# A change to a kernel

A Trainium2 kernel in raw Bass. Each change is traced through the code before it is run; then its result is given, and at the end why.

## The inputs

From the reference program:

~~~python
kernel_name = 'mk_early_fusion_d1_tok_img768_r4_19c204'
~~~

The reference program's inputs, by name, type and shape:

~~~text
x: float32 [16, 3, 96, 96]
txt: float32 [16, 77, 192]
L0_tok_proj_w: float32 [192, 768]
L0_tok_proj_b: float32 [192]
L0_attn_w_qkv: float32 [192, 576]
L0_attn_b_qkv: float32 [576]
L0_attn_scale: float32 [12]
L0_attn_w_proj: float32 [192, 192]
L0_attn_b_proj: float32 [192]
L0_ffn_posembed: float32 [16, 192]
L0_ffn_pos_w: float32 [192, 192]
L0_ffn_pos_b: float32 [192]
L0_ffn_gate_w: float32 [192, 192]
L0_ffn_gate_b: float32 [192]
L0_ffn_eg_w: float32 [16, 96, 192]
L0_ffn_eu_w: float32 [16, 96, 192]
L0_ffn_ed_w: float32 [16, 192, 192]
L0_ffn_sg_w: float32 [192, 384]
L0_ffn_su_w: float32 [192, 384]
L0_ffn_sd_w: float32 [384, 192]
L0_ffn_ln_g: float32 [192]
L0_ffn_ln_b: float32 [192]
L0_ffn_m1_w: float32 [192, 192]
L0_ffn_m1_b: float32 [192]
L0_ffn_m2_w: float32 [192, 192]
L0_ffn_m2_b: float32 [192]
~~~

## The kernel

This version passes the check below. Parts that the changes do not touch are left out, as marked.

~~~python
from contextlib import ExitStack
import concourse.bass as bass
from concourse import mybir
F32 = mybir.dt.float32
BF16 = mybir.dt.bfloat16
U16 = mybir.dt.uint16
U8 = mybir.dt.uint8
ALU = mybir.AluOpType
ACT = mybir.ActivationFunctionType
AX_X = mybir.AxisListType.X
IMAGES, CHANNELS, SIDE, PATCH = 16, 3, 96, 16
PATCHES = (SIDE // PATCH) ** 2
TEXT = 77
TOK = PATCHES + TEXT
TOKENS = IMAGES * TOK
PDIM = CHANNELS * PATCH * PATCH
PCH = PDIM // 128
D = 192
HALF = D // 2
HEADS, DH = 12, 16
HG = HEADS // 4
EXPERTS = 16
TOP = D // 2
ROUNDS = TOP // 8
SHARED = 2 * D
GRP = 4
BPT = EXPERTS // GRP
COLS = GRP * TOP
TILE = 128
OCT = 16
PER = TILE // OCT
LO, HI = 16, D // 16
STEP = 120
# ... lines 34 to 36 left out
LOW_P = 32
# ... lines 38 to 40 left out
EPS1, EPS2 = 1e-5, 1e-6
def build(nc, patches, txt, w_patch, b_patch, w_qk, scale, w_v, w_o, pos_t, w_pos, w_gate, b_gate, w_shared,
          w_sdown, w_exp, w_down, w_m1, w_m2, cols, ident_in, place_in, code_in, mask_in, out):
    tok_d = nc.dram_tensor("tok_d", [TOKENS, D], F32, kind="Internal").ap()
    norm_d = nc.dram_tensor("norm_d", [TOKENS, D], F32, kind="Internal").ap()
    normt_d = nc.dram_tensor("normt_d", [HALF, 2, TOKENS], F32, kind="Internal").ap()
    digit_d = nc.dram_tensor("digit_d", [2, 2, 2, TILE, COLS], BF16, kind="Internal").ap()
    with ExitStack() as ctx:
        def sb(name, shape, dt=F32):
            return ctx.enter_context(nc.sbuf_tensor(name, shape, dt))
        def sem(name):
            return ctx.enter_context(nc.semaphore(name))
        ident = sb("ident", [128, 128])
        wgate = sb("wgate", [HALF + 1, 2, EXPERTS, D])
        wshared = sb("wshared", [HALF, 2, 4, D])
        wsdown = sb("wsdown", [HALF, 4, D])
        wexp = sb("wexp", [TOP, EXPERTS, 2 * D])
        wdown = sb("wdown", [HALF, EXPERTS, 2, D])
        wm1 = sb("wm1", [HALF, 2, D])
        wm2 = sb("wm2", [HALF + 1, 2, D])
        colv = sb("colv", [HALF, 8])
        place = sb("place", [128, 16 + 128])
# ... lines 63 to 80 stand in the diff
        def sem(name):
# ... lines 82 to 91 stand in the diff
        pe_row = sb("pe_row", [EXPERTS, D])
        pe_col = sb("pe_col", [HALF, 2, EXPERTS])
        pstat = sb("pstat", [EXPERTS, 4])
        mask = sb("mask", [TOK, 4, TOK])
# ... lines 96 to 112 stand in the diff
        bst = sb("bst", [TOK, 6])
        mv = sb("mv", [TOK, 2])
        bst2 = sb("bst2", [TOK, 6])
        mv2 = sb("mv2", [TOK, 2])
        ve = sb("ve", [TOK, 2])
        rstd = sb("rstd", [TOK, 2])
        nmax = sb("nmax", [TOK, HEADS])
        rsum = sb("rsum", [TOK, HEADS])
        rinv = sb("rinv", [TOK, HEADS])
        early_in = sem("early_in")
        zeroed = sem("zeroed")
# ... lines 124 to 216 stand in the diff
                                 accum_out=pstat[:, 1:2]).then_inc(setup_act, 1)
# ... lines 218 to 253 stand in the diff
                wqk[:, :, 0:HG, :].rearrange("p k c (h d) -> p k (c h) d", h=4),
                wqk[:, :, 0:HG, :].rearrange("p k c (h d) -> p k (c h) d", h=4),
                bass.AP(tensor=scl[:].tensor, offset=scl[:].offset,
                        ap=[list(scl[:].ap[0]), [0, 2], [1, HEADS], [0, 32]]), ALU.mult).then_inc(setup_vec, 1)
            dve.wait_ge(setup_pe, 1)
            nc.vector.tensor_reduce(pstat[:, 0:1], ps[0:EXPERTS, 0, 0:D], AX_X, ALU.max, negate=True).then_inc(setup_vec, 1)
            dve.wait_ge(setup_act, 3)
# ... lines 261 to 309 stand in the diff
            for k in range(2):
# ... lines 311 to 317 stand in the diff
                                           ident[0:EXPERTS, 0:EXPERTS])
# ... lines 319 to 385 stand in the diff
PREPARE = 9
MISC_B, LOOK_B, XG_B, GU_B, Y_B, CODE_B = 0, 1, 3, 4, 5, 6
def units_of(m):
    first = [(0, None, 0), (1, None, 1)] if m == 0 else []
    return first + [(2 + GRP * m + j, GRP * m + j, None) for j in range(GRP)]
def unit_spots(m):
    n = len(units_of(m))
    return [3 + 3 * j for j in range(n)] if n == 4 else [2 + 2 * j for j in range(n)]
def gate_spots():
    return {3: (0, 0), 6: (0, 1), 11: (1, 0), 14: (1, 1)}
def experts(nc, sb, sem, tok_d, norm_d, normt_d, digit_d, out, ident, wgate, wshared, wsdown, wexp, wdown,
            wm1, wm2, colv, place, powers, codef, ps):
# ... lines 398 to 402 left out
    rows = sb("rows", [128, 2, OCT, COLS], BF16)
# ... lines 404 to 446 left out
    scaled, weighted, x_turned, xwt_ready = sem("scaled"), sem("weighted"), sem("x_turned"), sem("xwt_ready")
# ... lines 448 to 458 left out
    def steady(eng):
        eng.sem_inc(passed, 1)
    def slots(eng, slot):
        slot(0, 0, False)
        slot(0, 1, True)
        slot(0, 2, True)
        with eng.Fori(0, TILES - 2) as t:
            slot(t, 3, True)
            for g in range(3):
                slot(t + 1, g, True)
        slot(TILES - 2, 3, True)
        for g in range(BPT):
            slot(TILES - 1, g, True)
# ... lines 472 to 479 left out
    with nc.Block() as block:
        @block.sync
        def _(sp):
            def load_gate(t):
                sp.dma_start(nt_gate[0:HALF, :, :], normt_d[:, :, bass.ds(t * STEP, TILE)]).then_inc(nt_gate_in, 16)
                for j in range(PER):
                    src = norm_d[bass.ds(t * STEP + j * OCT, OCT), :].rearrange("o (hi lo) -> hi o lo", lo=LO)
                    sp.dma_start(hr[HI * j:HI * (j + 1), :, :], src).then_inc(hr_in, 16)
            def load_mlp(t):
                sp.dma_start(nt_mlp[:], normt_d[:, :, bass.ds(t * STEP, TILE)]).then_inc(nt_mlp_in, 16)
# ... lines 490 to 503 left out
            def slot(t, g, mlp):
                n, par = t * BPT + g, g % 2
                if g == 1 and not last_tile(t):
                    sp.wait_ge(gated, 2 * BPT * t + 2 * BPT)
                    steady(sp)
                    sp.wait_ge(split, t + 1)
                    steady(sp)
                    load_gate(t + 1)
                sp.wait_ge(coded, n + 1)
                steady(sp)
                sp.dma_start(digit_d[par].rearrange("a k p c -> p a k c"), dcode[:, par]).then_inc(digits_out, 16)
                sp.wait_ge(digits_out, 16 * n + 16)
                steady(sp)
                if not isinstance(n, int) or n >= 2:
                    sp.wait_ge(code_done, OCT * n - OCT)
                    steady(sp)
                for a in range(2):
                    sp.dma_start(rows[LOW_P * a:LOW_P * a + 2 * PER, par, :, :],
                                 digit_d[par, a].rearrange("k (t o) c -> (k t) o c", o=OCT)).then_inc(rows_in, 16)
                if g == 0 and mlp:
                    build_table(t, 1)
                if g == 2 and not last_tile(t):
                    sp.wait_ge(gate_up, UNITS * t + 2)
                    steady(sp)
                    load_mlp(t + 1)
                if g == 3:
                    sp.wait_ge(fin_ready, t)
                    steady(sp)
                    sp.dma_start(resid[:], tok_d[bass.ds(t * STEP, TILE), :]).then_inc(resid_in, 16)
                    if not last_tile(t):
                        build_table(t + 1, 0)
# ... lines 535 to 537 left out
        def _(dve):
            nc.vector.memset(nt_gate[HALF:HALF + 1, :, :], 1.0).then_inc(b_ones, 1)
            nc.vector.memset(st1[HALF:HALF + 1, :, :], 2.0).then_inc(b_ones, 1)
            nc.vector.memset(rows[:], 1.0).then_inc(b_ones, 1)
            nc.vector.memset(table[:], 0.0).then_inc(b_ones, 1)
            def slot(t, g, mlp):
                n, par = t * BPT + g, g % 2
                for pair in range(2):
                    dve.wait_ge(keys_ready, 2 * n + pair + 1)
# ... lines 547 to 551 left out
                    for r in range(ROUNDS):
                        at = slice(8 * r, 8 * r + 8)
                        for x, e in enumerate(two):
                            if r:
                                dve.wait_ge(chain, done - 1 + x)
                            nc.vector.max(vals[:, par, e, at], keys[:, g, e, :]).then_inc(chain, 1)
                        done += 2
                        for x, e in enumerate(two):
                            dve.wait_ge(chain, done - 1 + x)
# ... lines 561 to 706 left out
        def _(pool):
# ... lines 708 to 738 left out
            def slot(t, g, mlp):
                n, par = t * BPT + g, g % 2
                m = (g - 1) % BPT
                tm = t if g else t - 1
                units = units_of(m) if mlp else []
                spots = unit_spots(m)
                pool.wait_ge(weights_ready, n + 1)
                nc.gpsimd.tensor_tensor(einv[:, par, :], esum[:, par, :], powers[:, 4:8], ALU.pow).then_inc(inverted, 1)
                for o in range(OCT):
                    pool.wait_ge(looked_out, OCT * n + o + 1)
                    if mlp or o >= 4:
                        pool.wait_ge(placed, OCT * n + o - 3)
                    nc.gpsimd.tensor_tensor(picked[:, o % 4, :], looked_s[:, o % 4, :], code[:, o % 4, 1, :],
                                            ALU.mult).then_inc(picked_ready, 1)
                    if o == PREPARE and not (last_tile(t) and g == BPT - 1):
                        square(n + 1, 1 - par)
                    for (u, e, half), spot in zip(units, spots):
                        if spot == o:
                            hide(tm, u)
                    if g == 3 and not last_tile(t) and o in (1, 3, 5, 7):
                        split_part(t + 1, o // 2)
                    if g == 2 and mlp and o in FINAL_POOL and not (isinstance(t, int) and t == 0):
                        final(t - 1, FINAL_POOL[o])
                pool.wait_ge(scaled, n + 1)
                if mlp:
                    pool.wait_ge(x_turned, n)
                nc.gpsimd.tensor_tensor(xw[:], xs[:], ew[:, par], ALU.mult).then_inc(weighted, 1)
            def final(t, step):
# ... lines 767 to 778 left out
                if step == 2:
# ... lines 780 to 782 left out
                    nc.gpsimd.tensor_tensor(st1[0:HALF], zt[:], st1[0:HALF], ALU.add).then_inc(st1_ready, 1)
                if step == 3:
# ... lines 785 to 788 left out
                    nc.gpsimd.tensor_tensor(fin[:], m2s[:], resid[:], ALU.add).then_inc(fin_ready, 1)
                    pool.wait_ge(fin_ready, t + 1)
                    rows_out = TILE if last_tile(t) else STEP
                    pool.dma_start(out[bass.ds(t * STEP, rows_out), :], fin[0:rows_out, :]).then_inc(out_done, 16)
# ... lines 793 to 801 left out
        def _(pe):
            def gate(t, g, pair):
# ... lines 804 to 810 left out
                ins.then_inc(gated, 1)
            def make_code(n, par, o, first):
# ... lines 813 to 817 left out
                ins.then_inc(code_done, 1)
# ... lines 819 to 822 left out
            def look(n, o, first):
# ... lines 824 to 829 left out
                ins.then_inc(looked, 1)
# ... lines 831 to 836 left out
            def turn_x(n, t, g):
# ... lines 838 to 843 left out
                ins.then_inc(x_turned, 1)
            def up(tm, u, e, half):
# ... lines 846 to 861 left out
                ins.then_inc(gate_up, 1)
            def down(tm, u, e, half):
# ... lines 864 to 870 left out
                ins.then_inc(downed, 1)
            def final(t, step):
                if step == 0:
# ... lines 874 to 876 left out
                    ins.then_inc(y_turned, 1)
                if step == 1:
                    pe.wait_ge(zt_ready, t + 1)
                    for c in range(2):
                        for k in range(2):
                            ins = nc.tensor.matmul(ps[0:HALF, MISC_B, (2 + c) * TILE:(3 + c) * TILE],
                                                   wm1[:, k, c * HALF:(c + 1) * HALF], zt[:, k, :], start=(k == 0), stop=(k == 1))
                    ins.then_inc(m1_done, 1)
                if step == 2:
                    pe.wait_ge(st1_ready, t + 1)
                    for k in range(2):
                        ins = nc.tensor.matmul(ps[:, MISC_B, 0:D], st1[0:HALF + k, k, :], wm2[0:HALF + k, k, :],
                                               start=(k == 0), stop=(k == 1))
                    ins.then_inc(m2_done, 1)
            def slot(t, g, mlp):
                n, par = t * BPT + g, g % 2
# ... lines 893 to 899 left out
                for o in range(OCT):
# ... lines 901 to 905 left out
                    if o + 2 < OCT:
                        make_code(n, par, o + 2, False)
                    if o >= 3:
                        put(n, o - 3, not mlp)
                    if o in gates:
                        gb, pair = gates[o]
                        if gb == g - 1 and pair == 0 and mlp:
                            pe.wait_ge(xwt_ready, n)
                        gate(t + 1, gb, pair)
# ... lines 915 to 919 left out
                    if g == 2 and o in FINAL_PE and not (isinstance(t, int) and t == 0):
                        final(t - 1, FINAL_PE[o])
                more = not (last_tile(t) and g == BPT - 1)
                if more:
                    first_codes(n + 1, 1 - par, 0)
                put(n, OCT - 3, False)
                put(n, OCT - 2, False)
                if more:
                    first_codes(n + 1, 1 - par, 1)
# ... lines 929 to 935 left out
            for g in range(BPT):
                for pair in range(2):
                    gate(0, g, pair)
            first_codes(0, 0, 0)
            first_codes(0, 0, 1)
            slots(pe, slot)
            tm = TILES - 1
            turn_x(TILES * BPT - 1, TILES - 1, 3)
            rest_units = units_of(BPT - 1)
            for j, (u, e, half) in enumerate(rest_units):
                up(tm, u, e, half)
                if j:
                    down(tm, *rest_units[j - 1])
            down(tm, *rest_units[-1])
            for step in range(3):
                final(tm, step)
def kernel(**inputs):
    import numpy as np
    import concourse.bacc as _bacc
    from concourse import mybir as _mybir
# ... lines 956 to 963 stand in the diff
        return a
    side = SIDE // PATCH
    patches = g["x"].reshape(IMAGES, CHANNELS, side, PATCH, side, PATCH).transpose(0, 1, 3, 5, 2, 4)
    patches = patches.reshape(IMAGES, PCH, 128, PATCHES).transpose(0, 2, 1, 3)
    w_patch = g["L0_tok_proj_w"].T.reshape(PCH, 128, D).transpose(1, 0, 2)
    wqkv, bqkv = g["L0_attn_w_qkv"], g["L0_attn_b_qkv"]
    w_pad = np.zeros((D, 2 * HG, 4, 32), f32)
# ... lines 971 to 977 stand in the diff
        cols[0:HALF, 2 * j:2 * j + 2] = g[name].reshape(2, HALF).T
    cols[:, 8] = -0.5
    cols[:, 12:16] = -1.0
    code = np.zeros((128, 2, 128), f32)
    for a, n in enumerate((HI, LO)):
        for c in range(PER * n):
            at = LOW_P * a + c // n
            code[at, a, c], code[at + PER, a, c], code[LOW_P * a + 2 * PER, a, c] = -1.0, 2.0 * (c % n), 1.0 - (c % n) ** 2
    place = (np.arange(16 + 128)[None, :] == OCT * (p[:, None] // LO) + OCT - 1).astype(f32)
    mask = np.zeros((TOK, 4, TOK), f32)
    mask[np.arange(1, TOK), :, np.arange(1, TOK)] = MASKED
# ... lines 989 to 996 stand in the diff
        w_sdown=g["L0_ffn_sd_w"].reshape(4, HALF, D).transpose(1, 0, 2),
        w_exp=np.concatenate([g["L0_ffn_eg_w"], g["L0_ffn_eu_w"]], axis=2).transpose(1, 0, 2),
        w_down=g["L0_ffn_ed_w"].reshape(EXPERTS, 2, HALF, D).transpose(2, 0, 1, 3),
        w_m1=halves(g["L0_ffn_m1_w"]), w_m2=halves(g["L0_ffn_m2_w"], g["L0_ffn_m2_b"]), cols=cols,
        ident_in=np.eye(128, dtype=f32), place_in=place, code_in=code, mask_in=mask)
    nc = _bacc.Bacc("TRN2", target_bir_lowering=False, num_devices=1)
    args, maps = {}, {}
    for name, a in arrays.items():
        a = np.ascontiguousarray(a)
        maps[f"in_{name}"] = a
        args[name] = nc.dram_tensor(f"in_{name}", a.shape, _mybir.dt.from_np(a.dtype), kind="ExternalInput").ap()
# ... lines 1008 to 1010 left out
    return r.results[0]["out_0"].reshape(IMAGES, TOK, D)
~~~

## The check

Each version is built for the chip and then run in the instruction-level simulator with its race detector on. The run must end, and the outputs must be finite and agree with the reference within bounds. A version can fail by a data race, a semaphore race, a deadlock, NaN or inf, wrong values, a read of memory that it has not written, or a refusal by the build. The simulator fills memory that was never written with NaN and refuses most reads of bytes that still belong to an earlier tile.

## Change 1, to the kernel above

~~~diff
--- before.py
+++ after.py
@@ -63,18 +63,16 @@
         powers = sb("powers", [128, 8])
         codef = sb("codef", [128, 2, 128])
         ps = ctx.enter_context(nc.psum_tensor("ps", [128, 8, 512], F32))
-        consts_in = sem("consts_in")
-        stored = sem("stored")
-        consts = [(ident, ident_in), (wshared, w_shared), (wsdown, w_sdown), (wexp, w_exp), (wdown, w_down),
-                  (wm1, w_m1), (wm2, w_m2), (colv, cols[0:HALF, 0:8]), (place, place_in),
-                  (powers, cols[:, 8:16]), (codef, code_in)]
-        CONSTS = 16 * len(consts)
+        late_in = sem("late_in")
+        late = [(wshared, w_shared), (wsdown, w_sdown), (wexp, w_exp), (wdown, w_down), (wm1, w_m1), (wm2, w_m2),
+                (colv, cols[0:HALF, 0:8]), (place, place_in), (codef, code_in)]
         attention(nc, patches, txt, w_patch, b_patch, w_qk, scale, w_v, w_o, pos_t, w_pos, w_gate, b_gate, mask_in,
-                  tok_d, norm_d, normt_d, ident, wgate, powers, ps, consts, consts_in, CONSTS, stored)
+                  tok_d, norm_d, normt_d, ident, wgate, powers, ps, late, late_in,
+                  [(ident, ident_in), (powers, cols[:, 8:16])])
         experts(nc, sb, sem, tok_d, norm_d, normt_d, digit_d, out, ident, wgate, wshared, wsdown, wexp, wdown,
                 wm1, wm2, colv, place, powers, codef, ps)
 def attention(nc, patches, txt, w_patch, b_patch, w_qk, scale, w_v, w_o, pos_t, w_pos, w_gate, b_gate, mask_in,
-              tok_d, norm_d, normt_d, ident, wgate, powers, ps, consts, consts_in, CONSTS, stored):
+              tok_d, norm_d, normt_d, ident, wgate, powers, ps, late, late_in, early_consts):
     with ExitStack() as ctx:
         def sb(name, shape, dt=F32):
             return ctx.enter_context(nc.sbuf_tensor(name, shape, dt))
@@ -82,10 +80,10 @@
             return ctx.enter_context(nc.semaphore(name))
         wpatch = sb("wpatch", [128, PCH, D])
         bpatch = sb("bpatch", [1, D])
-        wqk = sb("wqk", [HALF + 1, 2, 2 * HG, 128])
-        scl = sb("scl", [HALF + 1, HG, 4])
-        wv = sb("wv", [HALF + 1, 2, D])
-        wo = sb("wo", [HALF + 1, 2, D])
+        wqk = sb("wqk", [128, 2, 2 * HG, 128])
+        scl = sb("scl", [128, HG, 4])
+        wv = sb("wv", [128, 2, D])
+        wo = sb("wo", [128, 2, D])
         post = sb("post", [HALF + 1, 2, EXPERTS])
         wpos = sb("wpos", [HALF + 1, 2, D])
         gatew = sb("gatew", [HALF, 2, D])
@@ -96,17 +94,18 @@
         maskb = sb("maskb", [TOK, 4, TOK], BF16)
         identb = sb("identb", [128, 128], BF16)
         ones = sb("ones", [1, 128])
-        patch = sb("patch", [128, PCH, PATCHES])
-        h = sb("h", [TOK, D])
+        patch = sb("patch", [128, 2, PCH, PATCHES])
+        h = sb("h", [TOK, 2, D])
+        hkept = sb("hkept", [TOK, 2, D])
         xn = sb("xn", [TOK, D])
-        xt = sb("xt", [HALF + 1, 2, TOK])
+        xt = sb("xt", [128, 2, TOK])
         qt = sb("qt", [128, HG, TOK])
         kz = sb("kz", [128, HG, 4, TOK])
         v = sb("v", [TOK, D])
         prob = sb("prob", [TOK, HEADS, TOK])
         probt = sb("probt", [TOK, HEADS, TOK])
         o = sb("o", [TOK, D])
-        ot = sb("ot", [HALF + 1, 2, TOK])
+        ot = sb("ot", [128, 2, TOK])
         h2 = sb("h2", [TOK, D])
         hs = sb("hs", [TOK, D])
         hst = sb("hst", [HALF, 2, TOK])
@@ -124,93 +123,126 @@
         setup_pe = sem("setup_pe")
         setup_vec = sem("setup_vec")
         setup_act = sem("setup_act")
-        patch_in = sem("patch_in")
-        text_in = sem("text_in")
-        embedded = sem("embedded")
-        tokens_ready = sem("tokens_ready")
-        stats1 = sem("stats1")
-        var1 = sem("var1")
-        ve1 = sem("ve1")
-        rstd1 = sem("rstd1")
-        normed = sem("normed")
-        transposed = sem("transposed")
-        xt_ready = sem("xt_ready")
-        qkv_done = sem("qkv_done")
-        q_ready = sem("q_ready")
-        k_ready = sem("k_ready")
-        v_ready = sem("v_ready")
-        scored = sem("scored")
-        max_ready = sem("max_ready")
+        patch_in = (sem("even_patch_in"), sem("odd_patch_in"))
+        text_in = (sem("even_text_in"), sem("odd_text_in"))
+        embedded, tokens_ready, kept = sem("embedded"), sem("tokens_ready"), sem("kept")
+        stats1, var1, ve1, rstd1, normed = sem("stats1"), sem("var1"), sem("ve1"), sem("rstd1"), sem("normed")
+        x_turned, xt_ready = sem("x_turned"), sem("xt_ready")
+        q_done, q_ready = sem("q_done"), sem("q_ready")
+        k_done, k_ready = sem("k_done"), sem("k_ready")
+        v_done, v_ready = sem("v_done"), sem("v_ready")
+        scored, max_ready = sem("scored"), sem("max_ready")
         probs = sem("probs")
         probs_turned = sem("probs_turned")
-        turned_act = sem("turned_act")
-        turned_vec = sem("turned_vec")
-        mixed = sem("mixed")
-        rinv_ready = sem("rinv_ready")
-        o_ready = sem("o_ready")
-        ot_ready = sem("ot_ready")
-        projected = sem("projected")
-        h2_ready = sem("h2_ready")
-        stats2 = sem("stats2")
-        var2 = sem("var2")
-        ve2 = sem("ve2")
-        rstd2 = sem("rstd2")
-        hs_ready = sem("hs_ready")
-        hst_ready = sem("hst_ready")
-        tok_out = sem("tok_out")
-        norm_out = sem("norm_out")
-        normt_out = sem("normt_out")
-        early = [(wpatch, w_patch), (bpatch, b_patch), (wqk, w_qk), (scl, scale), (wv, w_v), (wo, w_o),
-                 (post, pos_t), (wpos, w_pos), (gatew, w_gate), (mask, mask_in),
-                 (wgate, b_gate)]
-        EARLY = 16 * (len(early))
+        turned_act, turned_vec = sem("turned_act"), sem("turned_vec")
+        mixed, rinv_ready, o_ready = sem("mixed"), sem("rinv_ready"), sem("o_ready")
+        o_turned, ot_ready = sem("o_turned"), sem("ot_ready")
+        projected, h2_ready = sem("projected"), sem("h2_ready")
+        stats2, var2, ve2, rstd2, hs_ready = sem("stats2"), sem("var2"), sem("ve2"), sem("rstd2"), sem("hs_ready")
+        hs_turned, hst_ready = sem("hs_turned"), sem("hst_ready")
+        tok_out, norm_out, normt_out = sem("tok_out"), sem("norm_out"), sem("normt_out")
         passed = sem("passed")
+        EMBED_B, Q_B, K_B, SCORE_B, OUT_B = 0, 1, 2, 3, 6
+        early = early_consts + [(wpatch, w_patch), (bpatch, b_patch), (wqk, w_qk), (scl, scale), (wv, w_v), (wo, w_o),
+                                (post, pos_t), (wpos, w_pos), (gatew, w_gate), (mask, mask_in), (wgate, b_gate)]
+        EARLY = 16 * len(early)
         def steady(eng):
             eng.sem_inc(passed, 1)
+        def slots(eng, slot):
+            slot(0, 0, 0, None, None)
+            slot(1, 1, 1, 0, None)
+            with eng.Fori(0, (IMAGES - 2) // 2) as pair:
+                for par in range(2):
+                    k = pair * 2 + 2 + par
+                    slot(k, par, k, k - 1, k - 2)
+            slot(IMAGES, 0, None, IMAGES - 1, IMAGES - 2)
+            slot(IMAGES + 1, 1, None, None, IMAGES - 1)
+        def loads(i, par):
+            return 8 * (i - par) + 16
+        def later(i):
+            return not (isinstance(i, int) and i == 0)
+        def turn_view(bank):
+            return ps[0:HALF, bank, 256:512].rearrange("p (k j) -> p k j", k=2)[:, :, 0:TOK]
+        def out_view(k=None):
+            return ps[0:HALF, OUT_B, 0:256].rearrange("p (k j) -> p k j", k=2)[:, :, 0:TOK]
+        def heads_view(bank):
+            return bank.rearrange("p (c j) -> p c j", c=HG)
+        def quad_view(c):
+            return ps[0:TOK, SCORE_B + c, 0:4 * TOK].rearrange("p (h j) -> p h j", h=4)
         block = ctx.enter_context(nc.Block())
         @block.sync
         def _(sp):
+            def load(a, par):
+                if not isinstance(a, int) or a >= 2:
+                    sp.wait_ge(embedded, a - 1)
+                    steady(sp)
+                sp.dma_start(patch[:, par], patches[a]).then_inc(patch_in[par], 16)
+                if not isinstance(a, int) or a >= 2:
+                    sp.wait_ge(kept, a - 1)
+                    steady(sp)
+                    sp.wait_ge(normed, a - 1)
+                    steady(sp)
+                sp.dma_start(h[PATCHES:TOK, par, :], txt[a]).then_inc(text_in[par], 16)
             for dst, src in early:
                 if dst is scl:
-                    sp.dma_start(scl[:], bass.AP(tensor=scale.tensor, offset=0, ap=[[0, HALF + 1], [4, HG], [1, 4]])).then_inc(early_in, 16)
+                    sp.dma_start(scl[:], bass.AP(tensor=scale.tensor, offset=0, ap=[[0, 128], [4, HG], [1, 4]])).then_inc(early_in, 16)
                 elif dst is wgate:
                     sp.dma_start(wgate[HALF:HALF + 1, 1, :, :],
                                  bass.AP(tensor=b_gate.tensor, offset=0, ap=[[0, 1], [0, EXPERTS], [1, D]])).then_inc(early_in, 16)
                 else:
                     sp.dma_start(dst[:], src).then_inc(early_in, 16)
-            for dst, src in consts:
-                sp.dma_start(dst[:], src).then_inc(consts_in, 16)
-            with sp.Fori(0, IMAGES) as i:
-                sp.wait_ge(embedded, i)
-                sp.dma_start(patch[:], patches[i]).then_inc(patch_in, 16)
-                sp.wait_ge(h2_ready, i)
-                sp.dma_start(h[PATCHES:TOK, :], txt[i]).then_inc(text_in, 16)
-                sp.wait_ge(h2_ready, i + 1)
-                sp.dma_start(tok_d[bass.ds(i * TOK, TOK), :], h2[:]).then_inc(tok_out, 16)
-                sp.wait_ge(hs_ready, i + 1)
-                sp.dma_start(norm_d[bass.ds(i * TOK, TOK), :], hs[:]).then_inc(norm_out, 16)
-                sp.wait_ge(hst_ready, i + 1)
-                steady(sp)
-                sp.dma_start(normt_d[:, :, bass.ds(i * TOK, TOK)], hst[:]).then_inc(normt_out, 16)
+            load(0, 0)
+            for dst, src in late:
+                sp.dma_start(dst[:], src).then_inc(late_in, 16)
+            def slot(k, par, a, b, c):
+                if a is not None and not (isinstance(a, int) and a == IMAGES - 1):
+                    load(a + 1, 1 - par)
+                if c is not None:
+                    sp.wait_ge(h2_ready, c + 1)
+                    steady(sp)
+                    sp.dma_start(tok_d[bass.ds(c * TOK, TOK), :], h2[:]).then_inc(tok_out, 16)
+                    sp.wait_ge(hs_ready, c + 1)
+                    steady(sp)
+                    sp.dma_start(norm_d[bass.ds(c * TOK, TOK), :], hs[:]).then_inc(norm_out, 16)
+                    sp.wait_ge(hst_ready, c + 1)
+                    steady(sp)
+                    sp.dma_start(normt_d[:, :, bass.ds(c * TOK, TOK)], hst[:]).then_inc(normt_out, 16)
+            slot(0, 0, 0, None, None)
+            slot(1, 1, 1, 0, None)
+            with sp.Fori(0, (IMAGES - 4) // 2) as pair:
+                for par in range(2):
+                    k = pair * 2 + 2 + par
+                    slot(k, par, k, k - 1, k - 2)
+            for k in range(IMAGES - 2, IMAGES + 2):
+                slot(k, k % 2, k if k < IMAGES else None, k - 1, k - 2)
             sp.wait_ge(tok_out, 16 * IMAGES)
             sp.wait_ge(norm_out, 16 * IMAGES)
             sp.wait_ge(normt_out, 16 * IMAGES)
+            sp.wait_ge(late_in, 16 * len(late))
         @block.gpsimd
         def _(pool):
             nc.gpsimd.memset(kz[:], 0.0).then_inc(zeroed, 1)
-            pool.wait_ge(consts_in, CONSTS)
-            with pool.Fori(0, IMAGES) as i:
-                for n, (var, ready, done, eps, m) in enumerate(((var1, ve1, rstd1, EPS1, mv), (var2, ve2, rstd2, EPS1, mv2))):
-                    pool.wait_ge(var, i + 1)
+            pool.wait_ge(early_in, EARLY)
+            def spread(i, n, var, ready, done, m):
+                pool.wait_ge(var, i + 1)
+                steady(pool)
+                nc.gpsimd.tensor_scalar(ve[:, n:n + 1], m[:, 1:2], 1.0, EPS1, ALU.mult, ALU.add).then_inc(ready, 1)
+                pool.wait_ge(ready, i + 1)
+                nc.gpsimd.tensor_tensor(rstd[:, n:n + 1], ve[:, n:n + 1], powers[0:TOK, 0:1], ALU.pow).then_inc(done, 1)
+            def slot(k, par, a, b, c):
+                if a is not None:
+                    spread(a, 0, var1, ve1, rstd1, mv)
+                if c is not None:
+                    spread(c, 1, var2, ve2, rstd2, mv2)
+                if a is not None:
+                    pool.wait_ge(normed, a + 1)
                     steady(pool)
-                    nc.gpsimd.tensor_scalar(ve[:, n:n + 1], m[:, 1:2], 1.0, eps, ALU.mult, ALU.add).then_inc(ready, 1)
-                    pool.wait_ge(ready, i + 1)
-                    nc.gpsimd.tensor_tensor(rstd[:, n:n + 1], ve[:, n:n + 1], powers[0:TOK, 0:1], ALU.pow).then_inc(done, 1)
+                    nc.gpsimd.tensor_copy(hkept[:, par, :], h[:, par, :]).then_inc(kept, 1)
+            slots(pool, slot)
         @block.scalar
         def _(act):
             act.wait_ge(early_in, EARLY)
             nc.scalar.activation(maskb[:], mask[:], ACT.Copy).then_inc(setup_act, 1)
-            act.wait_ge(consts_in, CONSTS)
             nc.scalar.activation(identb[:], ident[:], ACT.Copy).then_inc(setup_act, 1)
             act.wait_ge(setup_vec, 2)
             nc.scalar.activation(pe_row[:], ps[0:EXPERTS, 0, 0:D], ACT.Exp, bias=pstat[:, 0:1],
@@ -218,36 +250,45 @@
             act.wait_ge(setup_pe, 2)
             nc.scalar.activation(pe_col[:], ps[0:HALF, 1, 0:2 * EXPERTS].rearrange("p (c e) -> p c e", c=2),
                                  ACT.Copy).then_inc(setup_act, 1)
-            with act.Fori(0, IMAGES) as i:
-                act.wait_ge(embedded, i + 1)
-                act.wait_ge(h2_ready, i)
-                nc.scalar.activation(h[0:PATCHES, :], ps[0:PATCHES, 0, 0:D], ACT.Copy).then_inc(tokens_ready, 1)
-                act.wait_ge(transposed, 3 * i + 1)
-                nc.scalar.activation(xt[0:HALF, :, :], turn_view(ps), ACT.Copy).then_inc(xt_ready, 1)
-                act.wait_ge(qkv_done, 3 * i + 2)
-                for j in range(2):
-                    nc.scalar.activation(kz[32 * j:32 * j + 32, :, j, :], heads_view(ps[32 * j:32 * j + 32, 3, 0:HG * TOK]),
-                                         ACT.Copy).then_inc(k_ready, 1)
-                act.wait_ge(qkv_done, 3 * i + 3)
-                nc.scalar.activation(v[:], ps[0:TOK, 4, 0:D], ACT.Copy).then_inc(v_ready, 1)
-                act.wait_ge(max_ready, i + 1)
-                for hd in range(HEADS):
-                    ins = nc.scalar.activation(prob[:, hd, :], ps[0:TOK, 5 + hd // 4, (hd % 4) * TOK:(hd % 4 + 1) * TOK],
-                                               ACT.Exp, bias=nmax[:, hd:hd + 1], accum_out=rsum[:, hd:hd + 1])
-                    if hd % 4 == 3:
-                        ins.then_inc(probs, 1)
-                for c in (0, 2):
-                    act.wait_ge(probs_turned, 3 * i + c + 1)
-                    nc.scalar.activation(probt[:, 4 * c:4 * c + 4, :], quad_view(ps, 2 + c), ACT.Copy).then_inc(turned_act, 1)
-                act.wait_ge(transposed, 3 * i + 2)
-                nc.scalar.activation(ot[0:HALF, :, :], turn_view(ps), ACT.Copy).then_inc(ot_ready, 1)
-                act.wait_ge(transposed, 3 * i + 3)
-                act.wait_ge(normt_out, 16 * i)
-                nc.scalar.activation(hst[:], turn_view(ps), ACT.Copy).then_inc(hst_ready, 1)
+            def slot(k, par, a, b, c):
+                if a is not None:
+                    act.wait_ge(embedded, a + 1)
+                    if not isinstance(a, int) or a >= 2:
+                        act.wait_ge(kept, a - 1)
+                        act.wait_ge(normed, a - 1)
+                    nc.scalar.activation(h[0:PATCHES, par, :], ps[0:PATCHES, EMBED_B, 0:D], ACT.Copy).then_inc(tokens_ready, 1)
+                if c is not None:
+                    act.wait_ge(o_turned, c + 1)
+                    nc.scalar.activation(ot[0:HALF, :, :], out_view(), ACT.Copy).then_inc(ot_ready, 1)
+                if a is not None:
+                    act.wait_ge(x_turned, a + 1)
+                    nc.scalar.activation(xt[0:HALF, :, :], turn_view(EMBED_B), ACT.Copy).then_inc(xt_ready, 1)
+                if b is not None:
+                    act.wait_ge(max_ready, b + 1)
+                    for hd in range(HEADS):
+                        ins = nc.scalar.activation(prob[:, hd, :],
+                                                   ps[0:TOK, SCORE_B + hd // 4, (hd % 4) * TOK:(hd % 4 + 1) * TOK],
+                                                   ACT.Exp, bias=nmax[:, hd:hd + 1], accum_out=rsum[:, hd:hd + 1])
+                        if hd % 4 == 3:
+                            ins.then_inc(probs, 1)
+                if c is not None:
+                    act.wait_ge(hs_turned, c + 1)
+                    if later(c):
+                        act.wait_ge(normt_out, 16 * c)
+                    nc.scalar.activation(hst[:], out_view(), ACT.Copy).then_inc(hst_ready, 1)
+                if b is not None:
+                    act.wait_ge(probs_turned, 3 * b + 3)
+                    nc.scalar.activation(probt[:, 8:12, :], quad_view(2), ACT.Copy).then_inc(turned_act, 1)
+                if a is not None:
+                    act.wait_ge(v_done, a + 1)
+                    if b is not None:
+                        act.wait_ge(mixed, b + 1)
+                    nc.scalar.activation(v[:], ps[0:TOK, EMBED_B, 0:D], ACT.Copy).then_inc(v_ready, 1)
+            slots(act, slot)
         @block.vector
         def _(dve):
-            nc.vector.memset(xt[HALF:HALF + 1, :, :], 1.0).then_inc(zeroed, 1)
-            nc.vector.memset(ot[HALF:HALF + 1, :, :], 1.0).then_inc(zeroed, 1)
+            nc.vector.memset(xt[HALF:128, :, :], 1.0).then_inc(zeroed, 1)
+            nc.vector.memset(ot[HALF:128, :, :], 1.0).then_inc(zeroed, 1)
             nc.vector.memset(ones[:], 1.0).then_inc(zeroed, 1)
             dve.wait_ge(early_in, EARLY)
             nc.vector.tensor_tensor(
@@ -261,49 +302,63 @@
             nc.vector.reciprocal(pstat[:, 2:3], pstat[:, 1:2]).then_inc(setup_vec, 1)
             dve.wait_ge(setup_vec, 3)
             nc.vector.tensor_scalar(pe_row[:], pe_row[:], pstat[:, 2:3], None, ALU.mult).then_inc(setup_vec, 1)
+            def stats(i, src, bstats, m, counted, var):
+                nc.vector.bn_stats(bstats[:], src).then_inc(counted, 1)
+                dve.wait_ge(counted, i + 1)
+                steady(dve)
+                nc.vector.bn_aggr(m[:], bstats[:]).then_inc(var, 1)
+            def norm(i, src, m, done, n, dst, ready):
+                dve.wait_ge(done, i + 1)
+                nc.vector.tensor_scalar(dst[:], src, m[:, 0:1], rstd[:, n:n + 1], ALU.subtract, ALU.mult).then_inc(ready, 1)
+            def slot(k, par, a, b, c):
+                if a is not None:
+                    dve.wait_ge(tokens_ready, a + 1)
+                    dve.wait_ge(text_in[par], loads(a, par))
+                    stats(a, h[:, par, :], bst, mv, stats1, var1)
+                    norm(a, h[:, par, :], mv, rstd1, 0, xn, normed)
+                if b is not None:
+                    dve.wait_ge(scored, b + 1)
+                    nc.vector.tensor_reduce(nmax[:], ps[0:TOK, SCORE_B:SCORE_B + HG, 0:4 * TOK].rearrange("p c (h j) -> p c h j", h=4),
+                                            AX_X, ALU.max, negate=True).then_inc(max_ready, 1)
+                if c is not None:
+                    dve.wait_ge(projected, c + 1)
+                    dve.wait_ge(kept, c + 1)
+                    if later(c):
+                        dve.wait_ge(tok_out, 16 * c)
+                    nc.vector.tensor_tensor(h2[:], ps[0:TOK, OUT_B, 256:256 + D], hkept[:, par, :], ALU.add).then_inc(h2_ready, 1)
+                    dve.wait_ge(h2_ready, c + 1)
+                    stats(c, h2[:], bst2, mv2, stats2, var2)
+                if a is not None:
+                    dve.wait_ge(q_done, a + 1)
+                    nc.vector.tensor_copy(qt[:], ps[:, Q_B, 0:HG * TOK].rearrange("p (c j) -> p c j", c=HG)).then_inc(q_ready, 1)
+                if c is not None:
+                    if later(c):
+                        dve.wait_ge(norm_out, 16 * c)
+                    norm(c, h2[:], mv2, rstd2, 1, hs, hs_ready)
+                if a is not None:
+                    dve.wait_ge(k_done, a + 1)
+                    for j in range(4):
+                        ins = nc.vector.tensor_copy(kz[32 * j:32 * j + 32, :, j, :], heads_view(ps[32 * j:32 * j + 32, K_B, 0:HG * TOK]))
+                        ins.then_inc(k_ready, 1)
+                if b is not None:
+                    for c4 in range(2):
+                        dve.wait_ge(probs_turned, 3 * b + c4 + 1)
+                        nc.vector.tensor_copy(probt[:, 4 * c4:4 * c4 + 4, :], quad_view(c4)).then_inc(turned_vec, 1)
+                    dve.wait_ge(probs, 3 * b + 3)
+                    nc.vector.reciprocal(rinv[:], rsum[:]).then_inc(rinv_ready, 1)
+                    dve.wait_ge(rinv_ready, b + 1)
+                    dve.wait_ge(mixed, b + 1)
+                    nc.vector.tensor_tensor(o[:].rearrange("p (h d) -> p h d", h=HEADS),
+                                            ps[0:TOK, SCORE_B, 0:D].rearrange("p (h d) -> p h d", h=HEADS),
+                                            bass.AP(tensor=rinv[:].tensor, offset=rinv[:].offset,
+                                                    ap=[list(rinv[:].ap[0]), [1, HEADS], [0, DH]]),
+                                            ALU.mult).then_inc(o_ready, 1)
+            slots(dve, slot)
             dve.wait_ge(setup_act, 4)
             for e in range(EXPERTS):
                 for k in range(2):
                     nc.vector.tensor_scalar(wgate[0:HALF, k, e, :], gatew[:, k, :], pe_col[:, k, e:e + 1], None,
                                             ALU.mult).then_inc(setup_vec, 1)
-            with dve.Fori(0, IMAGES) as i:
-                def norm(src, bstats, m, stats, var, done, n, dst, ready):
-                    nc.vector.bn_stats(bstats[:], src[:]).then_inc(stats, 1)
-                    dve.wait_ge(stats, i + 1)
-                    steady(dve)
-                    nc.vector.bn_aggr(m[:], bstats[:]).then_inc(var, 1)
-                    dve.wait_ge(done, i + 1)
-                    nc.vector.tensor_scalar(dst[:], src[:], m[:, 0:1], rstd[:, n:n + 1], ALU.subtract,
-                                            ALU.mult).then_inc(ready, 1)
-                dve.wait_ge(tokens_ready, i + 1)
-                dve.wait_ge(text_in, 16 * i + 16)
-                norm(h, bst, mv, stats1, var1, rstd1, 0, xn, normed)
-                dve.wait_ge(qkv_done, 3 * i + 1)
-                nc.vector.tensor_copy(qt[:], ps[:, 2, 0:HG * TOK].rearrange("p (c j) -> p c j", c=HG)).then_inc(q_ready, 1)
-                dve.wait_ge(qkv_done, 3 * i + 2)
-                for j in range(2, 4):
-                    nc.vector.tensor_copy(kz[32 * j:32 * j + 32, :, j, :],
-                                          heads_view(ps[32 * j:32 * j + 32, 3, 0:HG * TOK])).then_inc(k_ready, 1)
-                dve.wait_ge(scored, i + 1)
-                nc.vector.tensor_reduce(nmax[:], ps[0:TOK, 5:8, 0:4 * TOK].rearrange("p c (h j) -> p c h j", h=4),
-                                        AX_X, ALU.max, negate=True).then_inc(max_ready, 1)
-                dve.wait_ge(probs_turned, 3 * i + 2)
-                nc.vector.tensor_copy(probt[:, 4:8, :], quad_view(ps, 3)).then_inc(turned_vec, 1)
-                dve.wait_ge(probs, 3 * i + 3)
-                nc.vector.reciprocal(rinv[:], rsum[:]).then_inc(rinv_ready, 1)
-                dve.wait_ge(rinv_ready, i + 1)
-                dve.wait_ge(mixed, i + 1)
-                nc.vector.tensor_tensor(o[:].rearrange("p (h d) -> p h d", h=HEADS),
-                                        ps[0:TOK, 0, 0:D].rearrange("p (h d) -> p h d", h=HEADS),
-                                        bass.AP(tensor=rinv[:].tensor, offset=rinv[:].offset,
-                                                ap=[list(rinv[:].ap[0]), [1, HEADS], [0, DH]]),
-                                        ALU.mult).then_inc(o_ready, 1)
-                dve.wait_ge(projected, i + 1)
-                dve.wait_ge(tok_out, 16 * i)
-                nc.vector.tensor_tensor(h2[:], ps[0:TOK, 0, 256:256 + D], h[:], ALU.add).then_inc(h2_ready, 1)
-                dve.wait_ge(h2_ready, i + 1)
-                dve.wait_ge(norm_out, 16 * i)
-                norm(h2, bst2, mv2, stats2, var2, rstd2, 1, hs, hs_ready)
         @block.tensor
         def _(pe):
             pe.wait_ge(early_in, EARLY)
@@ -311,7 +366,6 @@
                 last = nc.tensor.matmul(ps[0:EXPERTS, 0, 0:D], post[0:HALF + k, k, :], wpos[0:HALF + k, k, :],
                                         start=(k == 0), stop=(k == 1))
             last.then_inc(setup_pe, 1)
-            pe.wait_ge(consts_in, CONSTS)
             pe.wait_ge(setup_vec, 4)
             for k in range(2):
                 last = nc.tensor.transpose(ps[0:HALF, 1, EXPERTS * k:EXPERTS * (k + 1)], pe_row[:, HALF * k:HALF * (k + 1)],
@@ -319,67 +373,82 @@
             last.then_inc(setup_pe, 1)
             pe.wait_ge(setup_act, 4)
             pe.wait_ge(zeroed, 4)
-            with pe.Fori(0, IMAGES) as i:
-                def turn(src):
+            def turn(src, bank, at):
+                for k in range(2):
+                    last = nc.tensor.transpose(ps[0:HALF, bank, at + 128 * k:at + 128 * k + TOK], src[:, HALF * k:HALF * (k + 1)],
+                                               ident[0:TOK, 0:TOK])
+                return last
+            def turn_probs(b, c):
+                pe.wait_ge(probs, 3 * b + c + 1)
+                for j in range(4):
+                    last = nc.tensor.transpose(ps[0:TOK, SCORE_B + c, j * TOK:(j + 1) * TOK], prob[:, 4 * c + j, :],
+                                               ident[0:TOK, 0:TOK])
+                last.then_inc(probs_turned, 1)
+            def project_heads(w, bank, done):
+                for c in range(HG):
                     for k in range(2):
-                        last = nc.tensor.transpose(ps[0:HALF, 1, 128 * k:128 * k + TOK], src[:, HALF * k:HALF * (k + 1)],
-                                                   ident[0:TOK, 0:TOK])
-                    last.then_inc(transposed, 1)
-                pe.wait_ge(patch_in, 16 * i + 16)
-                pe.wait_ge(h2_ready, i)
-                for c in range(PCH):
-                    nc.tensor.matmul(ps[0:PATCHES, 0, 0:D], patch[:, c, :], wpatch[:, c, :], start=(c == 0), stop=False)
-                nc.tensor.matmul(ps[0:PATCHES, 0, 0:D], ones[0:1, 0:PATCHES], bpatch[:], start=False,
-                                 stop=True).then_inc(embedded, 1)
-                pe.wait_ge(normed, i + 1)
-                pe.wait_ge(hst_ready, i)
-                turn(xn)
-                pe.wait_ge(xt_ready, i + 1)
-                for w in range(2):
-                    for c in range(HG):
-                        for k in range(2):
-                            last = nc.tensor.matmul(ps[:, 2 + w, c * TOK:(c + 1) * TOK], wqk[0:HALF + k, k, HG * w + c, :],
-                                                    xt[0:HALF + k, k, :], start=(k == 0), stop=(k == 1))
-                    last.then_inc(qkv_done, 1)
-                for k in range(2):
-                    last = nc.tensor.matmul(ps[0:TOK, 4, 0:D], xt[0:HALF + k, k, :], wv[0:HALF + k, k, :],
-                                            start=(k == 0), stop=(k == 1))
-                last.then_inc(qkv_done, 1)
-                for c in range(HG):
-                    nc.tensor.matmul(ps[0:TOK, 5 + c, 0:4 * TOK], identb[0:TOK, 0:TOK], maskb[:], start=True, stop=False)
-                pe.wait_ge(q_ready, i + 1)
-                pe.wait_ge(k_ready, 4 * i + 4)
-                for c in range(HG):
-                    last = nc.tensor.matmul(ps[0:TOK, 5 + c, 0:4 * TOK], qt[:, c, :], kz[:, c, :, :], start=False, stop=True)
-                last.then_inc(scored, 1)
-                pe.wait_ge(v_ready, i + 1)
-                for c in range(HG):
-                    pe.wait_ge(probs, 3 * i + c + 1)
-                    for j in range(4):
-                        last = nc.tensor.transpose(ps[0:TOK, 2 + c, j * TOK:(j + 1) * TOK], prob[:, 4 * c + j, :],
-                                                   ident[0:TOK, 0:TOK])
-                    last.then_inc(probs_turned, 1)
-                pe.wait_ge(turned_act, 2 * i + 2)
-                pe.wait_ge(turned_vec, i + 1)
-                for hd in range(HEADS):
-                    last = nc.tensor.matmul(ps[0:TOK, 0, hd * DH:(hd + 1) * DH], probt[:, hd, :], v[:, hd * DH:(hd + 1) * DH],
-                                            start=True, stop=True)
-                last.then_inc(mixed, 1)
-                pe.wait_ge(o_ready, i + 1)
-                turn(o)
-                pe.wait_ge(ot_ready, i + 1)
-                for k in range(2):
-                    last = nc.tensor.matmul(ps[0:TOK, 0, 256:256 + D], ot[0:HALF + k, k, :], wo[0:HALF + k, k, :],
-                                            start=(k == 0), stop=(k == 1))
-                last.then_inc(projected, 1)
-                pe.wait_ge(hs_ready, i + 1)
-                turn(hs)
-def turn_view(ps):
-    return ps[0:HALF, 1, 0:256].rearrange("p (k j) -> p k j", k=2)[:, :, 0:TOK]
-def heads_view(bank):
-    return bank.rearrange("p (c j) -> p c j", c=HG)
-def quad_view(ps, bank):
-    return ps[0:TOK, bank, 0:4 * TOK].rearrange("p (h j) -> p h j", h=4)
+                        last = nc.tensor.matmul(ps[:, bank, c * TOK:(c + 1) * TOK], wqk[:, k, HG * w + c, :], xt[:, k, :],
+                                                start=(k == 0), stop=(k == 1))
+                last.then_inc(done, 1)
+            def slot(k, par, a, b, c):
+                if a is not None:
+                    pe.wait_ge(patch_in[par], loads(a, par))
+                    if later(a):
+                        pe.wait_ge(v_ready, a)
+                    for ch in range(PCH):
+                        nc.tensor.matmul(ps[0:PATCHES, EMBED_B, 0:D], patch[:, par, ch, :], wpatch[:, ch, :], start=(ch == 0),
+                                         stop=False)
+                    nc.tensor.matmul(ps[0:PATCHES, EMBED_B, 0:D], ones[0:1, 0:PATCHES], bpatch[:], start=False,
+                                     stop=True).then_inc(embedded, 1)
+                if c is not None:
+                    pe.wait_ge(o_ready, c + 1)
+                    if later(c):
+                        pe.wait_ge(hst_ready, c)
+                    turn(o, OUT_B, 0).then_inc(o_turned, 1)
+                if b is not None:
+                    if later(b):
+                        pe.wait_ge(o_ready, b)
+                    for q in range(HG):
+                        nc.tensor.matmul(ps[0:TOK, SCORE_B + q, 0:4 * TOK], identb[0:TOK, 0:TOK], maskb[:], start=True, stop=False)
+                    pe.wait_ge(q_ready, b + 1)
+                    pe.wait_ge(k_ready, 4 * b + 4)
+                    for q in range(HG):
+                        last = nc.tensor.matmul(ps[0:TOK, SCORE_B + q, 0:4 * TOK], qt[:, q, :], kz[:, q, :, :], start=False,
+                                                stop=True)
+                    last.then_inc(scored, 1)
+                if c is not None:
+                    pe.wait_ge(ot_ready, c + 1)
+                    for k2 in range(2):
+                        last = nc.tensor.matmul(ps[0:TOK, OUT_B, 256:256 + D], ot[:, k2, :], wo[:, k2, :], start=(k2 == 0),
+                                                stop=(k2 == 1))
+                    last.then_inc(projected, 1)
+                if a is not None:
+                    pe.wait_ge(normed, a + 1)
+                    turn(xn, EMBED_B, 256).then_inc(x_turned, 1)
+                    pe.wait_ge(xt_ready, a + 1)
+                    project_heads(0, Q_B, q_done)
+                    project_heads(1, K_B, k_done)
+                if b is not None:
+                    turn_probs(b, 0)
+                if a is not None:
+                    for k2 in range(2):
+                        last = nc.tensor.matmul(ps[0:TOK, EMBED_B, 0:D], xt[:, k2, :], wv[:, k2, :], start=(k2 == 0), stop=(k2 == 1))
+                    last.then_inc(v_done, 1)
+                if b is not None:
+                    turn_probs(b, 1)
+                if c is not None:
+                    pe.wait_ge(hs_ready, c + 1)
+                    turn(hs, OUT_B, 0).then_inc(hs_turned, 1)
+                if b is not None:
+                    turn_probs(b, 2)
+                    pe.wait_ge(turned_act, b + 1)
+                    pe.wait_ge(turned_vec, 2 * b + 2)
+                    pe.wait_ge(v_ready, b + 1)
+                    for hd in range(HEADS):
+                        last = nc.tensor.matmul(ps[0:TOK, SCORE_B, hd * DH:(hd + 1) * DH], probt[:, hd, :],
+                                                v[:, hd * DH:(hd + 1) * DH], start=True, stop=True)
+                    last.then_inc(mixed, 1)
+            slots(pe, slot)
 FINAL_ACT = {1: 0, 3: 1, 5: 2, 8: 3, 12: 4}
 FINAL_PE = {4: 0, 7: 1, 11: 2}
 FINAL_POOL = {0: 0, 2: 1, 9: 2, 13: 3}
@@ -956,8 +1025,8 @@
     from concourse.bass_utils import run_bass_kernel_spmd as _run
     g = {k: np.asarray(v) for k, v in inputs.items()}
     f32 = np.float32
-    def halves(w, b=None):
-        a = np.zeros((HALF + (b is not None), 2, w.shape[1]), f32)
+    def halves(w, b=None, rows=None):
+        a = np.zeros((rows or HALF + (b is not None), 2, w.shape[1]), f32)
         a[0:HALF, 0], a[0:HALF, 1] = w[0:HALF], w[HALF:D]
         if b is not None:
             a[HALF, 1] = b
@@ -971,7 +1040,7 @@
     b_pad = np.zeros((2 * HG, 4, 32), f32)
     w_pad[..., 0:DH] = wqkv[:, 0:2 * D].reshape(D, 2 * HG, 4, DH)
     b_pad[..., 0:DH] = bqkv[0:2 * D].reshape(2 * HG, 4, DH)
-    w_qk = halves(w_pad.reshape(D, -1), b_pad.reshape(-1)).reshape(HALF + 1, 2, 2 * HG, 128)
+    w_qk = halves(w_pad.reshape(D, -1), b_pad.reshape(-1), 128).reshape(128, 2, 2 * HG, 128)
     p = np.arange(128)
     cols = np.zeros((128, 16), f32)
     for j, name in enumerate(("L0_ffn_m1_b", "L0_ffn_ln_g", "L0_ffn_ln_b")):
@@ -989,8 +1058,8 @@
     pos_t = halves(g["L0_ffn_posembed"].T, np.ones(EXPERTS, f32))
     arrays = dict(
         patches=patches, txt=g["txt"], w_patch=w_patch, b_patch=g["L0_tok_proj_b"][None, :], w_qk=w_qk,
-        scale=g["L0_attn_scale"], w_v=halves(wqkv[:, 2 * D:], bqkv[2 * D:]),
-        w_o=halves(g["L0_attn_w_proj"], g["L0_attn_b_proj"]),
+        scale=g["L0_attn_scale"], w_v=halves(wqkv[:, 2 * D:], bqkv[2 * D:], 128),
+        w_o=halves(g["L0_attn_w_proj"], g["L0_attn_b_proj"], 128),
         pos_t=pos_t, w_pos=halves(g["L0_ffn_pos_w"], g["L0_ffn_pos_b"]), w_gate=halves(g["L0_ffn_gate_w"]),
         b_gate=g["L0_ffn_gate_b"],
         w_shared=halves(np.concatenate([g["L0_ffn_sg_w"], g["L0_ffn_su_w"]], axis=1)).reshape(HALF, 2, 4, D),
~~~

### Trace

**Step 1. The diff in order.**
- build: `consts_in` and `stored` go. `late_in` counts nine loads, and `ident` and `powers` move to `early`.
- attention: `wqk`, `scl`, `wv`, `wo`, `xt` and `ot` grow to 128 partitions. `patch` and `h` get two halves, and `hkept` is new.
- semaphores: `patch_in` and `text_in` become pairs, `transposed` splits in three, `qkv_done` splits in three, `kept` is new. Banks: EMBED 0, Q 1, K 2, SCORE 3-5, OUT 6.
- all engines: a three-stage slot pipeline (a, b=k-1, c=k-2). SP has its own loop.
- DVE: the `wgate` product moves behind the slots.
- host: `halves` gets `rows`, and three weights are padded to 128.

**Step 2. Padding.** Do rows 97-127 add anything? `a = np.zeros((rows or ...` leaves them 0, and `a[HALF, 1] = b` puts the bias in row 96 of k=1. `memset(xt[HALF:128...], 1.0)` starts at partition 96 and makes the moving rows 1.0. Each product there is 0, except the bias row. `scl` is loaded with `[0, 128]`, so the scale product reads written bytes on every partition. `ot` and `wo` follow the same arithmetic.

**Step 3. Constants.** `early` has 13 entries, so EARLY is 208. Who reads `ident` before it lands? PE and ACT wait `early_in, EARLY`. Pool waits on it before `powers`. The nine late tensors have no reader printed in attention, and `sp.wait_ge(late_in, 16 * len(late))` waits for the total, 144, inside the block.

**Step 4. Trips.** `slots` runs k=0, 1, then seven pairs for 2..15, then 16 (b=15, c=14) and 17 (c=15). SP runs 0, 1, six pairs for 2..13, then 14..17. Loads: image 0 up front, slot k loads k+1, and the guard `a == IMAGES - 1` stops at 15. `loads`: i=0 gives 16, i=1 gives 16, i=2 gives 32, i=15 gives 128; each half has eight loads, so 128 agrees. c has the parity of k, so `hkept[:, par]` selects c's half.

**Step 5. Shared DMA semaphores.** Can two loads in flight meet one wait? Load a needs `embedded >= a-1`, and PE embedded image a-2 only after its `patch_in[par]` wait. The text load needs `normed >= a-1`, behind DVE's `text_in` wait. One load per semaphore is in flight. For stores, DVE writes h2(c) only after `tok_out >= 16c`; hs uses `norm_out` and hst uses `normt_out` likewise.

**Step 6. `h` and `hkept`.** ACT overwrites h rows 0:36 after `kept >= a-1` and `normed >= a-1`, and SP's text load waits for the same two. Is Pool's copy into `hkept[:, par]` ahead of DVE's read for c=a-2? Pool first runs `spread(c, 1, var2...)`, and var2 c+1 follows h2(c) on DVE. The read is over. DVE itself waits `kept >= c+1`.

**Step 7. Bank 0.** PE embeds after `v_ready >= a`; ACT copies after `embedded`. The turn of xn at columns 256-496 waits `normed`, which needs `tokens_ready`, so ACT is off the bank. The v matmul follows `xt_ready`. ACT's v copy follows `v_done`, and the next embed waits for it. In slot 0, setup's reads of banks 0 and 1 are closed by `setup_act, 4`.

**Step 8. Banks 1-2.** Slot 1 writes Q(1) after `q_ready >= 1` and `k_ready >= 4`, waited for in the b part just before. K is copied wholly by DVE now, four increments per image, so `4 * b + 4` has one source. qt and kz of b are read by the score matmuls before `q_done` and `k_done` of a. The Trainium skill's TensorE page says that matmuls complete in program order, so DVE's overwrite is behind those reads. kz's zero fill is in `zeroed, 4`.

**Step 9. Banks 3-5.** Mask matmuls for b wait `o_ready >= b`, the last reader of bank 3; the quad reads were closed by `turned_act` and `turned_vec` before mixed(b-1). DVE's max precedes ACT's exp by `max_ready`. Turn c waits `3*b+c+1`, so ACT has left that bank. DVE takes quads 0 and 1, giving 2b+2, and ACT takes quad 2, giving b+1. Mixed overwrites bank 3 after both. No other matmul falls between the mask's start and the closing score matmul.

**Step 10. Bank 6.** The turn of o(c) waits `hst_ready >= c`; that count implies hs_turned, hs_ready and the h2 read of c-1. Projection at 256-447 waits `ot_ready`. The turn of hs waits `hs_ready`, which is behind h2's PSUM read. The views take only the 113 written columns of each 128.

**Step 11. Single buffers.** xn(a) is rewritten after tokens_ready, hence embedded(a), after turn xn(a-1). v(a) waits `mixed >= b+1`. prob(b) waits max_ready, hence scored(b), after all turns of b-1. rsum and nmax: DVE's reciprocal(b-1) precedes its max(b), and it waited for all the exps. o(b) waits mixed(b), after turn o(c) in PE order. hs(c) waits projected(c), after turn hs(c-1). probt(b) follows probs_turned(b), after mixed(b-1). rstd columns are rewritten after a var increment issued behind the norm that read them; the VectorE queue is strict FIFO.

**Step 12. Same-engine reads.** bn_stats to bn_aggr waits `counted`; h2 to stats waits `h2_ready`; rinv waits `rinv_ready`; ve to pow waits `ready`. mv's read in norm is behind rstd, which Pool made after var. Each one has a wait.

**Step 13. Deadlock, slot 2 (a=2, b=1, c=0).** PE embeds 2, turns o(0), scores 1 and waits ot(0). ACT does h(2), then ot(0). PE projects and waits normed(2), which DVE and Pool reach without PE. ACT copies xt, then runs exp(1) after DVE's max. DVE then needs projected(0) and kept(0), from Pool slot 0. PE makes q, k, turn 0, v, turn 1, and waits hs(0): DVE has q_done, and Pool's rstd2 needs only var2(0). PE turns hs, ACT copies hst, then quad 2. Mixed(1) needs v(1), from slot 1. ACT's v(2) waits mixed(1). SP's load 3 needs kept >= 2, which is Pool slot 1. No cycle appears. In slot 17, DVE and PE run only c=15, whose o_ready came in slot 16.

**Step 14. Late `wgate`.** Its product waits `setup_act, 4`, and gatew is in early. No printed wait on `setup_vec` goes above 4. Its readers are in `experts`, after the block.

**Step 15. Space and names.** patch, h and hkept add about 3.2 KB per partition to a set far below 208 KiB. The name `x_turned` also exists in `experts`, but the attention stack has closed by then. Whether the builder minds a repeated name or the extra loop registers is unseen.

**Step 16. Weighing.** No fault was found. The riskiest new access is Pool's write of `hkept[:, par]` against DVE's read two images back, closed by `pool.wait_ge(var, i + 1)` in `spread(c, 1, ...)`. The forecast is a pass, with the remaining doubt on builder limits and on left-out lines.

Verdict before the run: it passes the check (chance of passing: 85 in 100).

### Result

The version passed the check.

## Why change 1 passed

A near version failed with a semaphore race:

~~~text
SemaphoreRace: PE (I-693) waits for semaphore $106 patch_in >= 16, which can be met by SP (I-65) (incremented it to 16) and also by SP (I-76) (incremented it to 32): on hardware the wait may pass after either.
~~~

From that version to this one:

~~~diff
--- before.py
+++ after.py
@@ -124,5 +124,6 @@
         setup_vec = sem("setup_vec")
         setup_act = sem("setup_act")
-        patch_in, text_in = sem("patch_in"), sem("text_in")
+        patch_in = (sem("even_patch_in"), sem("odd_patch_in"))
+        text_in = (sem("even_text_in"), sem("odd_text_in"))
         embedded, tokens_ready, kept = sem("embedded"), sem("tokens_ready"), sem("kept")
         stats1, var1, ve1, rstd1, normed = sem("stats1"), sem("var1"), sem("ve1"), sem("rstd1"), sem("normed")
@@ -157,4 +158,6 @@
             slot(IMAGES, 0, None, IMAGES - 1, IMAGES - 2)
             slot(IMAGES + 1, 1, None, None, IMAGES - 1)
+        def loads(i, par):
+            return 8 * (i - par) + 16
         def later(i):
             return not (isinstance(i, int) and i == 0)
@@ -174,5 +177,5 @@
                     sp.wait_ge(embedded, a - 1)
                     steady(sp)
-                sp.dma_start(patch[:, par], patches[a]).then_inc(patch_in, 16)
+                sp.dma_start(patch[:, par], patches[a]).then_inc(patch_in[par], 16)
                 if not isinstance(a, int) or a >= 2:
                     sp.wait_ge(kept, a - 1)
@@ -180,5 +183,5 @@
                     sp.wait_ge(normed, a - 1)
                     steady(sp)
-                sp.dma_start(h[PATCHES:TOK, par, :], txt[a]).then_inc(text_in, 16)
+                sp.dma_start(h[PATCHES:TOK, par, :], txt[a]).then_inc(text_in[par], 16)
             for dst, src in early:
                 if dst is scl:
@@ -311,5 +314,5 @@
                 if a is not None:
                     dve.wait_ge(tokens_ready, a + 1)
-                    dve.wait_ge(text_in, 16 * a + 16)
+                    dve.wait_ge(text_in[par], loads(a, par))
                     stats(a, h[:, par, :], bst, mv, stats1, var1)
                     norm(a, h[:, par, :], mv, rstd1, 0, xn, normed)
@@ -390,5 +393,5 @@
             def slot(k, par, a, b, c):
                 if a is not None:
-                    pe.wait_ge(patch_in, 16 * a + 16)
+                    pe.wait_ge(patch_in[par], loads(a, par))
                     if later(a):
                         pe.wait_ge(v_ready, a)
~~~

The easiest place to break is the load completion count. SP issues `load(0, 0)` and then `load(1, 1)` in slot 0. For a below 2 neither `embedded` nor `kept` is waited on, so both patch loads can be in flight. Later, `load(a + 1, ...)` waits only for `embedded` >= a, that is for image a-1, so loads a and a+1 may again overlap.

The near version counted both on one `patch_in`. PE's wait for 16 could then be met by I-65 or by I-76, as the message says: the second load's increments could release the embed of image 0. The Trainium skill's DMA page gives the same rule: DMAs finish independently on up to 16 engines, so two in flight must not share a semaphore when a wait counts only one of them.

The passing version uses `.then_inc(patch_in[par], 16)` and `pe.wait_ge(patch_in[par], loads(a, par))`. Images 0, 1, 2 and 15 wait for 16, 16, 32 and 128. The next load of the same parity is gated by `sp.wait_ge(embedded, a - 1)`, and that embed sits behind PE's wait for load a-2. So one load at most is open per semaphore.

`text_in[par]` is built alike, with `normed` >= a-1 behind DVE's text wait. The message names only `patch_in`; the text half of the single-semaphore form has no message of its own.

On a chip. No chip run of this version is shown, and a pass in the simulator leaves that open.

The trace in hindsight. The forecast was right. Step 5 decided it: it asked whether two loads in flight can meet one wait, and closed it by the `embedded` and `normed` gates on each parity semaphore. Step 4 supplied the counts 16, 16, 32 and 128, which recount correctly. The pass settles for the checker the doubts of step 15 about the repeated name `x_turned` and the loop registers. Step 14 leaned on printed waits only, as parts of `experts` are left out.

To carry over. When a change lets the load for the next image start before the current one is consumed, check for each wait on a completion semaphore that every load it does not count is ordered after the wait or after the completion of the loads it counts.
